# A change to a kernel

A Trainium2 kernel in raw Bass. Each change is traced through the code before it is run; then its result is given, and at the end why.

## The inputs

From the reference program:

~~~python
kernel_name = 'mk_seq_postln_d1_jaxref_r8_d81b5e'
_drawn_inputs = setup_inputs
def setup_inputs(seed: int=0):
    np.random.seed(seed)
    _w = jnp.asarray
    def _L0_attn_setup():
        import jax, jax.numpy as jnp
        import numpy as np
        D_MODEL = 128
        D_STATE = 128
        BATCH = 8
        SEQ = 512
        key = jax.random.key(seed)
        ks = jax.random.split(key, 10)
        s = 0.1
        return {'x': jax.random.normal(ks[0], (BATCH, SEQ, D_MODEL), dtype=jnp.float32), 'Wi': jax.random.normal(ks[1], (D_STATE, D_MODEL), dtype=jnp.float32) * 0.02, 'bi': jnp.zeros((D_STATE,), dtype=jnp.float32), 'Ws': jax.random.normal(ks[2], (D_STATE, D_MODEL), dtype=jnp.float32) * 0.02, 'bs': jnp.zeros((D_STATE,), dtype=jnp.float32), 'Wo': jax.random.normal(ks[3], (D_MODEL, D_STATE), dtype=jnp.float32) * 0.02, 'bo': jnp.zeros((D_MODEL,), dtype=jnp.float32), 'A': jax.random.normal(ks[4], (D_STATE, D_STATE), dtype=jnp.float32) * s, 'B': jax.random.normal(ks[5], (D_STATE, D_STATE), dtype=jnp.float32) * s, 'C': jax.random.normal(ks[6], (D_STATE, D_STATE), dtype=jnp.float32) * s}
    _L0_attn_in = _L0_attn_setup()
    def _L0_ffn_setup():
        import jax, jax.numpy as jnp
        import numpy as np
        DIM = 128
        HIDDEN = 384
        SCALE = 1.0 / 127.0
        def _dequant(w_int, dtype):
            return w_int.astype(dtype) * jnp.asarray(SCALE, dtype)
        key = jax.random.key(seed)
        k_x, k_g, k_u, k_d = jax.random.split(key, 4)
        x = jax.random.normal(k_x, (4, 256, DIM), dtype=jnp.float32)
        w_gate = jax.random.randint(k_g, (HIDDEN, DIM), -127, 128, dtype=jnp.int32)
        w_up = jax.random.randint(k_u, (HIDDEN, DIM), -127, 128, dtype=jnp.int32)
        w_down = jax.random.randint(k_d, (DIM, HIDDEN), -127, 128, dtype=jnp.int32)
        return {'x': x, 'w_gate': w_gate, 'w_up': w_up, 'w_down': w_down}
    _L0_ffn_in = _L0_ffn_setup()
    _d = {'L0_attn_x': _L0_attn_in['x'], 'L0_attn_Wi': _L0_attn_in['Wi'], 'L0_attn_bi': _L0_attn_in['bi'], 'L0_attn_Ws': _L0_attn_in['Ws'], 'L0_attn_bs': _L0_attn_in['bs'], 'L0_attn_Wo': _L0_attn_in['Wo'], 'L0_attn_bo': _L0_attn_in['bo'], 'L0_attn_A': _L0_attn_in['A'], 'L0_attn_B': _L0_attn_in['B'], 'L0_attn_C': _L0_attn_in['C'], 'L0_ffn_w_gate': _L0_ffn_in['w_gate'], 'L0_ffn_w_up': _L0_ffn_in['w_up'], 'L0_ffn_w_down': _L0_ffn_in['w_down']}
    _x0 = _d['L0_attn_x']
    _d['L0_attn_x'] = jax.random.normal(jax.random.fold_in(jax.random.key(seed), 1), (8, 512, 128), dtype=_x0.dtype)
    del _x0
    return _d
def setup_inputs(seed=0):
    import zlib
    import numpy as np
    out = dict(_drawn_inputs(seed))
    spreads = {'L0_attn_bi': (0.0, 0.1), 'L0_attn_bs': (0.0, 0.1), 'L0_attn_bo': (0.0, 0.1)}
    factors = {}
    for name, (base, spread) in spreads.items():
        noise = np.random.default_rng([zlib.crc32(name.encode()), seed]).standard_normal(out[name].shape)
        drawn = base * np.exp(spread * noise) if base else spread * noise
        out[name] = jnp.asarray(drawn.astype(out[name].dtype))
    for name, factor in factors.items():
        out[name] = (out[name] * factor).astype(out[name].dtype)
    return out
~~~

## The kernel

This version passes the check below.

~~~python
import concourse.bass as bass
from concourse import mybir
from contextlib import ExitStack
BATCH, SEQ, D, HIDDEN = 8, 512, 128, 384
STEPS = 16
BLK = STEPS * BATCH
NBLK = SEQ // STEPS
HT = HIDDEN // D
EPS = 1e-5
SCALE = 1.0 / 127.0
RSQRT_MAGIC = 0x5F3759DF - 0x40000000 - 0x00400000
NEWTON = 3
X_CHUNKS = [(0, 2 * BLK), (2 * BLK, SEQ * BATCH)]
TAIL_WARM = 8
WARM = 448
def post_ln_recurrent_block(nc, x_t, w_chain, w_out, bo_row, w_gate_up, w_down, out):
    fp32, int32 = mybir.dt.float32, mybir.dt.int32
    ALU = mybir.AluOpType
    TANH = mybir.ActivationFunctionType.Tanh
    ctx = ExitStack()
    with ctx:
        def sb(name, shape, dt=fp32):
            return ctx.enter_context(nc.sbuf_tensor(name, shape, dt))
        def bank(name):
            return ctx.enter_context(nc.psum_tensor(name, [128, 512], fp32))
        def sem(name):
            return ctx.enter_context(nc.semaphore(name))
        x_sb = sb("x_sb", [D, SEQ * BATCH])
        wc = sb("wc", [D, 4 * D + 2])
        A_T, B_T, Wi, Ws = (wc[:, i * D:(i + 1) * D] for i in range(4))
        bs_col, bi_col = wc[:, 4 * D:4 * D + 1], wc[:, 4 * D + 1:4 * D + 2]
        wo = sb("wo", [D, 2 * D])
        C, Wo_T = wo[:, 0:D], wo[:, D:2 * D]
        bo_sb = sb("bo_sb", [1, D])
        wgu_int = sb("wgu_int", [D, 2 * HIDDEN], int32)
        wd_int = sb("wd_int", [D, HT * D], int32)
        wgu = sb("wgu", [D, 2 * HIDDEN])
        wd = sb("wd", [D, HT * D])
        prev_x_T = sb("prev_x_T", [D, 2 * D])
        AWs_T, BWi_T = prev_x_T[:, 0:D], prev_x_T[:, D:2 * D]
        WoC_T = sb("WoC_T", [D, D])
        mix_x_T = sb("mix_x_T", [D, D])
        z_bias = sb("z_bias", [1, D])
        bs_wide, bi_wide = sb("bs_wide", [D, BLK]), sb("bi_wide", [D, BLK])
        out_bias = sb("out_bias", [1, D])
        warm = sb("warm", [128, 512], mybir.dt.bfloat16)
        ones = sb("ones", [128, BLK])
        ident = sb("ident", [128, 128])
        x_blk = sb("x_blk", [D, 2, BLK])
        h = sb("h", [D, 2, BLK])
        x1 = sb("x1", [BLK, 2, D])
        x1_T = sb("x1_T", [D, BLK])
        th = sb("th", [D, HT, BLK])
        gt = sb("gt", [D, HT, BLK])
        hid = sb("hid", [D, HT, BLK])
        y = sb("y", [BLK, 2, D])
        stats = sb("stats", [BLK, 2, 6])
        mv = sb("mv", [BLK, 2, 2])
        rs = sb("rs", [BLK, 2, 3])
        pre = [bank("pre_even"), bank("pre_odd")]
        mix_ps, x1T_ps, gate_ps, up_ps, down_ps = (
            bank(n) for n in ("mix_ps", "x1T_ps", "gate_ps", "up_ps", "down_ps"))
        warm_ps = bank("warm_ps")
        last_gate = [pre[0], pre[1], gate_ps]
        last_up = [up_ps, x1T_ps, mix_ps]
        wc_loaded, wo_loaded, ffn_loaded = sem("wc_loaded"), sem("wo_loaded"), sem("ffn_loaded")
        x_loaded = [sem(f"x_loaded{i}") for i in range(len(X_CHUNKS))]
        warm_ready = sem("warm_ready")
        consts_ready = sem("consts_ready")
        products = sem("products")
        wide_ready = sem("wide_ready")
        folded = sem("folded")
        weights_ready = sem("weights_ready")
        x_blk_ready = sem("x_blk_ready")
        x_blk_used = sem("x_blk_used")
        z_ready = sem("z_ready")
        h_ready = sem("h_ready")
        mix_ready = sem("mix_ready")
        x1_ready = sem("x1_ready")
        x1T_ready, x1T_copied = sem("x1T_ready"), sem("x1T_copied")
        gate_ready, up_ready = sem("gate_ready"), sem("up_ready")
        th_ready = sem("th_ready")
        hid_ready = sem("hid_ready")
        down_ready = sem("down_ready")
        y_ready = sem("y_ready")
        y_stored = [sem("y_stored_even"), sem("y_stored_odd")]
        dve_step = sem("dve_step")
        LAST = NBLK - 1
        block = ctx.enter_context(nc.Block())
        @block.sync
        def _(sp):
            sp.dma_start(wc[:], w_chain[:, :]).then_inc(wc_loaded, 16)
            sp.dma_start(wo[:], w_out[:, :]).then_inc(wo_loaded, 16)
            sp.dma_start(bo_sb[:], bo_row[:, :]).then_inc(wo_loaded, 16)
            a, b = X_CHUNKS[1]
            sp.dma_start(x_sb[:, a:b], x_t[:, a:b]).then_inc(x_loaded[1], 16)
            def store(k, parity):
                sp.wait_ge(y_ready, k + 1)
                sp.dma_start(out[bass.ds(k * BLK, BLK), :], y[:, parity, :]).then_inc(y_stored[parity], 16)
            with nc.sync.Fori(0, NBLK // 2) as j:
                store(j * 2, 0)
                store(j * 2 + 1, 1)
            for parity in range(2):
                sp.wait_ge(y_stored[parity], 16 * (NBLK // 2))
        @block.gpsimd
        def _(pool):
            nc.gpsimd.memset(ones[:], 1.0).then_inc(consts_ready, 1)
            pool.wait_ge(consts_ready, 1)
            nc.gpsimd.affine_select(out=ident[:], in_=ones[:], compare_op=ALU.is_equal, fill=0.0,
                                    base=0, pattern=[[-1, 128]],
                                    channel_multiplier=1).then_inc(consts_ready, 1)
            def copy_x(k, parity, first=False):
                if not first:
                    pool.wait_ge(x_blk_used, k - 1)
                nc.gpsimd.tensor_copy(x_blk[:, parity, :],
                                      x_sb[:, bass.ds(k * BLK, BLK)]).then_inc(x_blk_ready, 1)
            pool.wait_ge(x_loaded[0], 16)
            copy_x(0, 0, first=True)
            copy_x(1, 1, first=True)
            pool.wait_ge(x_loaded[1], 16)
            with nc.gpsimd.Fori(1, NBLK // 2) as j:
                copy_x(j * 2, 0)
                copy_x(j * 2 + 1, 1)
        @block.scalar
        def _(act):
            a, b = X_CHUNKS[0]
            act.dma_start(x_sb[:, a:b], x_t[:, a:b]).then_inc(x_loaded[0], 16)
            act.dma_start(wgu_int[:], w_gate_up[:, :]).then_inc(ffn_loaded, 16)
            act.dma_start(wd_int[:], w_down[:, :]).then_inc(ffn_loaded, 16)
            def chain_tanh(k, i, parity):
                act.wait_ge(z_ready, k * STEPS + i + 1)
                nc.scalar.activation(h[:, parity, i * BATCH:(i + 1) * BATCH],
                                     pre[parity][:, i * BATCH:(i + 1) * BATCH],
                                     TANH).then_inc(h_ready, 1)
            def gate_tanh(k, j, gate_ps=gate_ps, tile=0):
                act.wait_ge(gate_ready, k + 1 + tile)
                nc.scalar.activation(th[:, j, :], gate_ps[:, j * BLK:(j + 1) * BLK], TANH,
                                     scale=0.5).then_inc(th_ready, 1)
            def period(k, parity, ffn=True):
                for i in range(STEPS):
                    chain_tanh(k, i, parity)
                    if ffn and 12 <= i < 12 + HT:
                        gate_tanh(k - 1, i - 12)
            period(0, 0, ffn=False)
            period(1, 1)
            with nc.scalar.Fori(1, NBLK // 2 - 1) as j:
                period(j * 2, 0)
                period(j * 2 + 1, 1)
            period(LAST - 1, 0)
            period(LAST, 1)
            for j in range(HT):
                gate_tanh(LAST, j, gate_ps=last_gate[j], tile=j)
        @block.tensor
        def _(pe):
            mm = nc.tensor.matmul
            def chain_step(k, i, parity):
                at = i * BATCH
                rhs = h[:, parity, at - BATCH:at] if i else h[:, 1 - parity, BLK - BATCH:BLK]
                pe.wait_ge(h_ready, k * STEPS + i)
                mm(pre[parity][:, at:at + BATCH], A_T, rhs, start=False, stop=True,
                   skip_group_check=True).then_inc(z_ready, 1)
            def pre_x(k, parity):
                mm(pre[parity][:, 0:BLK], BWi_T, x_sb[:, bass.ds(k * BLK, BLK)],
                   start=True, stop=False, skip_group_check=True)
            def pre_prev_x(k, parity):
                mm(pre[parity][:, 0:BLK], AWs_T, x_sb[:, bass.ds(k * BLK - BATCH, BLK)],
                   start=False, stop=False, skip_group_check=True)
            def pre_bias(parity):
                mm(pre[parity][:, 0:BLK], z_bias[:], ones[0:1, :], start=False, stop=True,
                   skip_group_check=True)
            def keep_warm(columns):
                mm(warm_ps[:, 0:columns], warm[:, 0:128], warm[:, 0:columns], start=True, stop=True)
            def mix_bias():
                mm(mix_ps[:, 0:D], ones[0:1, :], out_bias[:], start=True, stop=False)
            def mix_x(k, parity):
                pe.wait_ge(x_blk_ready, k + 1)
                mm(mix_ps[:, 0:D], x_blk[:, parity, :], mix_x_T[:], start=False,
                   stop=False).then_inc(x_blk_used, 1)
            def mix_h(parity):
                mm(mix_ps[:, 0:D], h[:, parity, :], WoC_T[:], start=False,
                   stop=True).then_inc(mix_ready, 1)
            def transpose_x1(k, parity):
                pe.wait_ge(x1_ready, k + 1)
                nc.tensor.transpose(x1T_ps[:, 0:BLK], x1[:, parity, :],
                                    ident[:]).then_inc(x1T_ready, 1)
            def gate(k, j, gate_ps=gate_ps, each=False):
                pe.wait_ge(x1T_copied, k + 1)
                last = mm(gate_ps[:, j * BLK:(j + 1) * BLK], wgu[:, j * D:(j + 1) * D], x1_T[:],
                          start=True, stop=True)
                if each or j == HT - 1:
                    last.then_inc(gate_ready, 1)
            def up(j, up_ps=up_ps, each=False):
                last = mm(up_ps[:, j * BLK:(j + 1) * BLK], wgu[:, HIDDEN + j * D:HIDDEN + (j + 1) * D],
                          x1_T[:], start=True, stop=True)
                if each or j == HT - 1:
                    last.then_inc(up_ready, 1)
            def residual(k, first=False):
                if not first:
                    pe.wait_ge(y_ready, k)
                mm(down_ps[:, 0:D], x1_T[:], ident[:], start=True, stop=False)
            def down(k, j, tile=0):
                pe.wait_ge(hid_ready, k + 1 + tile)
                last = mm(down_ps[:, 0:D], hid[:, j, :], wd[:, j * D:(j + 1) * D],
                          start=False, stop=(j == HT - 1))
                if j == HT - 1:
                    last.then_inc(down_ready, 1)
            def period(k, parity, ffn_down=2, nxt=True):
                for i in range(STEPS):
                    chain_step(k, i, parity)
                    keep_warm(512 if i == 7 else WARM // 2 if i == 8 else WARM)
                    if not ffn_down and 4 <= i < 8:
                        keep_warm(192)
                    if i == 0:
                        mix_h(1 - parity)
                    if i == 1 and nxt:
                        pre_x(k + 1, 1 - parity)
                    if i == 2 and nxt:
                        pre_prev_x(k + 1, 1 - parity)
                    if i == 3 and nxt:
                        pre_bias(1 - parity)
                    if i == 4 and ffn_down:
                        residual(k - 2, first=(ffn_down == 1))
                    if 5 <= i < 5 + HT and ffn_down:
                        down(k - 2, i - 5)
                    if i == 8:
                        transpose_x1(k - 1, 1 - parity)
                        mix_bias()
                    if 9 <= i < 9 + HT:
                        gate(k - 1, i - 9)
                    if 12 <= i < 12 + HT:
                        up(i - 12)
                    if i == STEPS - 1:
                        mix_x(k, parity)
            pe.wait_ge(warm_ready, 1)
            for _ in range(6):
                keep_warm(496)
            pe.wait_ge(wc_loaded, 16)
            mm(gate_ps[:, 0:D], Wi, B_T, start=True, stop=True).then_inc(products, 1)
            mm(up_ps[:, 0:D], Ws, A_T, start=True, stop=True).then_inc(products, 1)
            pe.wait_ge(wide_ready, 2)
            mm(pre[0][:, 0:BLK], B_T, bi_wide[:], start=True, stop=False, skip_group_check=True)
            mm(pre[0][:, BATCH:BLK], A_T, bs_wide[:, 0:BLK - BATCH], start=False, stop=False,
               skip_group_check=True)
            pe.wait_ge(folded, 1)
            pe.wait_ge(x_loaded[0], 16)
            mm(pre[0][:, 0:BLK], BWi_T, x_sb[:, 0:BLK], start=False, stop=False, skip_group_check=True)
            pe.wait_ge(folded, 2)
            mm(pre[0][:, BATCH:BLK], AWs_T, x_sb[:, 0:BLK - BATCH], start=False, stop=True,
               skip_group_check=True).then_inc(z_ready, 1)
            for i in range(1, STEPS):
                chain_step(0, i, 0)
                keep_warm(WARM // 2 if i in (11, 15) else WARM)
                if i in (6, 7, 10, 12, 13, 14):
                    keep_warm(192)
                if i == 1:
                    pre_x(1, 1)
                if i == 2:
                    pre_prev_x(1, 1)
                if i == 3:
                    pe.wait_ge(consts_ready, 2)
                    mm(mix_ps[0:1, 0:D], bs_col, A_T, start=True, stop=False)
                if i == 4:
                    mm(mix_ps[0:1, 0:D], bi_col, B_T, start=False, stop=True).then_inc(products, 1)
                if i == 5:
                    pe.wait_ge(wo_loaded, 32)
                    mm(gate_ps[:, 0:D], C, Wo_T, start=True, stop=True).then_inc(products, 1)
                if i == 8:
                    pe.wait_ge(folded, 3)
                    pre_bias(1)
                if i == 9:
                    pe.wait_ge(folded, 4)
                    mm(up_ps[:, 0:D], Ws, WoC_T[:], start=True, stop=True).then_inc(products, 1)
                if i == 11:
                    mm(down_ps[0:1, 0:D], bs_col, WoC_T[:], start=True, stop=False)
                    mm(down_ps[0:1, 0:D], ones[0:1, 0:1], bo_sb[:], start=False,
                       stop=True).then_inc(products, 1)
            pe.wait_ge(folded, 6)
            mix_bias()
            mix_x(0, 0)
            pe.wait_ge(x_loaded[1], 16)
            pe.wait_ge(weights_ready, 2)
            period(1, 1, ffn_down=0)
            period(2, 0, ffn_down=1)
            period(3, 1)
            with nc.tensor.Fori(2, NBLK // 2 - 1) as j:
                period(j * 2, 0)
                period(j * 2 + 1, 1)
            period(LAST - 1, 0)
            period(LAST, 1, nxt=False)
            pe.wait_ge(h_ready, SEQ)
            mix_h(1)
            keep_warm(512)
            residual(LAST - 1)
            for j in range(HT):
                down(LAST - 1, j)
            for _ in range(TAIL_WARM):
                keep_warm(512)
            transpose_x1(LAST, 1)
            keep_warm(512)
            keep_warm(512)
            for j in range(HT):
                gate(LAST, j, gate_ps=last_gate[j], each=True)
            for j in range(HT):
                up(j, up_ps=last_up[j], each=True)
            keep_warm(512)
            residual(LAST)
            for j in range(HT):
                down(LAST, j, tile=j)
        @block.vector
        def _(dve):
            class Counter:
                at = 0
            def signal(ins):
                Counter.at = Counter.at + 1
                ins.then_inc(dve_step, 1)
                return Counter.at
            def scratch(n):
                return mv[:, n, 0:1], mv[:, n, 1:2], rs[:, n, 0:1], rs[:, n, 1:2], rs[:, n, 2:3]
            def ln_stats(v, n):
                return signal(nc.vector.bn_stats(stats[:, n, :], v))
            def ln_moments(n, before):
                dve.wait_ge(dve_step, before)
                if not isinstance(before, int):
                    nc.vector.nop(nofuse=True)
                return signal(nc.vector.bn_aggr(mv[:, n, :], stats[:, n, :]))
            def ln_half(n, before):
                mean, var, nh, r, t = scratch(n)
                dve.wait_ge(dve_step, before)
                return signal(nc.vector.tensor_scalar(nh, var, EPS, -0.5, ALU.add, ALU.mult))
            def ln_guess(n, before):
                mean, var, nh, r, t = scratch(n)
                dve.wait_ge(dve_step, before)
                return signal(nc.vector.tensor_scalar(r.bitcast(int32), nh.bitcast(int32), -0.5,
                                                      float(RSQRT_MAGIC), ALU.mult, ALU.add))
            def ln_square(n, before):
                mean, var, nh, r, t = scratch(n)
                dve.wait_ge(dve_step, before)
                return signal(nc.vector.scalar_tensor_tensor(out=t, in0=r, scalar=nh, in1=r,
                                                             op0=ALU.mult, op1=ALU.mult))
            def ln_improve(n, before):
                mean, var, nh, r, t = scratch(n)
                dve.wait_ge(dve_step, before)
                return signal(nc.vector.scalar_tensor_tensor(out=r, in0=t, scalar=1.5, in1=r,
                                                             op0=ALU.add, op1=ALU.mult))
            def ln_out(dst, v, n, before, done):
                mean, var, nh, r, t = scratch(n)
                dve.wait_ge(dve_step, before)
                nc.vector.tensor_scalar(dst, v, mean, r, ALU.subtract, ALU.mult).then_inc(done, 1)
            def ln_root(n, at):
                at = ln_guess(n, ln_half(n, ln_moments(n, at)))
                for _ in range(NEWTON):
                    at = ln_improve(n, ln_square(n, at))
                return at
            assert NEWTON == 3
            LN_OPS = 4 + 2 * NEWTON
            def norm1(k, parity):
                dve.wait_ge(mix_ready, k + 1)
                v = mix_ps[:, 0:D]
                ln_out(x1[:, parity, :], v, 0, ln_root(0, ln_stats(v, 0)), x1_ready)
            def copy_x1T(k):
                dve.wait_ge(x1T_ready, k + 1)
                nc.vector.tensor_copy(x1_T[:], x1T_ps[:, 0:BLK]).then_inc(x1T_copied, 1)
            def tiles(ps):
                return ps[:, 0:HT * BLK].rearrange("p (j n) -> p j n", j=HT)
            def hidden(k):
                dve.wait_ge(th_ready, HT * (k + 1))
                gated = signal(nc.vector.scalar_tensor_tensor(
                    out=gt[:], in0=th[:], scalar=1.0, in1=tiles(gate_ps), op0=ALU.add, op1=ALU.mult))
                dve.wait_ge(dve_step, gated)
                dve.wait_ge(up_ready, k + 1)
                nc.vector.tensor_tensor(hid[:], gt[:], tiles(up_ps), ALU.mult).then_inc(hid_ready, 1)
            def last_gated(j):
                dve.wait_ge(th_ready, HT * LAST + j + 1)
                return signal(nc.vector.scalar_tensor_tensor(
                    out=gt[:, j, :], in0=th[:, j, :], scalar=1.0,
                    in1=last_gate[j][:, j * BLK:(j + 1) * BLK], op0=ALU.add, op1=ALU.mult))
            def last_hidden(j, gated):
                dve.wait_ge(dve_step, gated)
                dve.wait_ge(up_ready, LAST + 1 + j)
                nc.vector.tensor_tensor(hid[:, j, :], gt[:, j, :],
                                        last_up[j][:, j * BLK:(j + 1) * BLK],
                                        ALU.mult).then_inc(hid_ready, 1)
            def norm2(k, parity, stored=None):
                dve.wait_ge(down_ready, k + 1)
                v = down_ps[:, 0:D]
                root = ln_root(1, ln_stats(v, 1))
                if stored is not None:
                    dve.wait_ge(y_stored[parity], stored * 16)
                ln_out(y[:, parity, :], v, 1, root, y_ready)
            nc.vector.memset(warm[:], 0.0).then_inc(warm_ready, 1)
            dve.wait_ge(consts_ready, 2)
            dve.wait_ge(wc_loaded, 16)
            nc.vector.tensor_scalar(bi_wide[:], ones[:], bi_col, None, ALU.mult).then_inc(wide_ready, 1)
            nc.vector.tensor_scalar(bs_wide[:], ones[:], bs_col, None, ALU.mult).then_inc(wide_ready, 1)
            dve.wait_ge(products, 1)
            nc.vector.tensor_copy(BWi_T, gate_ps[:, 0:D]).then_inc(folded, 1)
            dve.wait_ge(products, 2)
            nc.vector.tensor_copy(AWs_T, up_ps[:, 0:D]).then_inc(folded, 1)
            dve.wait_ge(products, 3)
            nc.vector.tensor_copy(z_bias[:], mix_ps[0:1, 0:D]).then_inc(folded, 1)
            dve.wait_ge(products, 4)
            nc.vector.tensor_copy(WoC_T[:], gate_ps[:, 0:D]).then_inc(folded, 1)
            dve.wait_ge(products, 5)
            nc.vector.tensor_tensor(mix_x_T[:], ident[:], up_ps[:, 0:D], ALU.add).then_inc(folded, 1)
            dve.wait_ge(products, 6)
            nc.vector.tensor_copy(out_bias[:], down_ps[0:1, 0:D]).then_inc(folded, 1)
            dve.wait_ge(ffn_loaded, 32)
            nc.vector.tensor_scalar(wgu[:], wgu_int[:], SCALE, None, ALU.mult).then_inc(weights_ready, 1)
            nc.vector.tensor_scalar(wd[:], wd_int[:], SCALE, 0.5, ALU.mult, ALU.mult).then_inc(weights_ready, 1)
            norm1(0, 0)
            copy_x1T(0)
            hidden(0)
            norm1(1, 1)
            copy_x1T(1)
            norm2(0, 0)
            hidden(1)
            norm1(2, 0)
            copy_x1T(2)
            norm2(1, 1)
            hidden(2)
            ahead = Counter.at
            per_period = 2 * LN_OPS + 1
            def period(k, parity, stored):
                norm1(k - 1, 1 - parity)
                copy_x1T(k - 1)
                norm2(k - 2, parity, stored)
                hidden(k - 1)
            with nc.vector.Fori(2, NBLK // 2) as j:
                Counter.at = (j - 2) * (2 * per_period) + ahead
                period(j * 2, 0, j - 1)
                period(j * 2 + 1, 1, j - 1)
            Counter.at = ahead + (NBLK - 4) * per_period
            dve.wait_ge(mix_ready, LAST + 1)
            v = mix_ps[:, 0:D]
            first = ln_guess(0, ln_half(0, ln_moments(0, ln_stats(v, 0))))
            first = ln_improve(0, ln_square(0, first))
            first = ln_square(0, first)
            dve.wait_ge(down_ready, LAST)
            w = down_ps[:, 0:D]
            second = ln_stats(w, 1)
            first = ln_improve(0, first)
            second = ln_moments(1, second)
            first = ln_square(0, first)
            second = ln_half(1, second)
            first = ln_improve(0, first)
            second = ln_guess(1, second)
            ln_out(x1[:, 1, :], v, 0, first, x1_ready)
            second = ln_improve(1, ln_square(1, second))
            second = ln_square(1, second)
            copy_x1T(LAST)
            second = ln_improve(1, second)
            second = ln_improve(1, ln_square(1, second))
            dve.wait_ge(y_stored[0], 16 * (NBLK // 2 - 1))
            ln_out(y[:, 0, :], w, 1, second, y_ready)
            gated = [last_gated(0), last_gated(1)]
            last_hidden(0, gated[0])
            gated += [last_gated(2)]
            last_hidden(1, gated[1])
            last_hidden(2, gated[2])
            norm2(LAST, 1, NBLK // 2 - 1)
def kernel(L0_attn_x, L0_attn_Wi, L0_attn_bi, L0_attn_Ws, L0_attn_bs, L0_attn_Wo, L0_attn_bo,
           L0_attn_A, L0_attn_B, L0_attn_C, L0_ffn_w_gate, L0_ffn_w_up, L0_ffn_w_down):
    import numpy as np
    import concourse.bacc as bacc
    from concourse.bass_utils import run_bass_kernel_spmd
    cat = np.concatenate
    arrays = {
        "x_t": np.ascontiguousarray(np.transpose(L0_attn_x, (2, 1, 0))).reshape(D, SEQ * BATCH),
        "w_chain": cat([np.transpose(L0_attn_A), np.transpose(L0_attn_B), L0_attn_Wi, L0_attn_Ws,
                        np.reshape(L0_attn_bs, (D, 1)), np.reshape(L0_attn_bi, (D, 1))], axis=1),
        "w_out": cat([L0_attn_C, np.transpose(L0_attn_Wo)], axis=1),
        "bo_row": np.reshape(L0_attn_bo, (1, D)),
        "w_gate_up": cat([np.transpose(L0_ffn_w_gate), np.transpose(L0_ffn_w_up)], axis=1),
        "w_down": np.transpose(np.reshape(np.transpose(L0_ffn_w_down), (HT, D, D)), (1, 0, 2)).reshape(D, HT * D),
    }
    arrays = {n: np.ascontiguousarray(a) for n, a in arrays.items()}
    nc = bacc.Bacc("TRN2", target_bir_lowering=False, num_devices=1)
    ins = [nc.dram_tensor(n, a.shape, mybir.dt.from_np(a.dtype), kind="ExternalInput").ap()
           for n, a in arrays.items()]
    out = nc.dram_tensor("out", (SEQ * BATCH, D), mybir.dt.float32, kind="ExternalOutput").ap()
    post_ln_recurrent_block(nc, *ins, out)
    r = run_bass_kernel_spmd(nc, [arrays], core_ids=[0])
    rows = r.results[0]["out"]
    return np.ascontiguousarray(np.transpose(np.reshape(rows, (SEQ, BATCH, D)), (1, 0, 2)))
~~~

## The check

Each version is built for the chip and then run in the instruction-level simulator with its race detector on. The run must end, and the outputs must be finite and agree with the reference within bounds. A version can fail by a data race, a semaphore race, a deadlock, NaN or inf, wrong values, a read of memory that it has not written, or a refusal by the build. The simulator fills memory that was never written with NaN and refuses most reads of bytes that still belong to an earlier tile.

## Change 1, to the kernel above

~~~diff
--- before.py
+++ after.py
@@ -31,7 +31,7 @@
         bs_col, bi_col = wc[:, 4 * D:4 * D + 1], wc[:, 4 * D + 1:4 * D + 2]
         wo = sb("wo", [D, 2 * D])
         C, Wo_T = wo[:, 0:D], wo[:, D:2 * D]
-        bo_sb = sb("bo_sb", [1, D])
+        bo_sb = sb("bo_sb", [D, D])
         wgu_int = sb("wgu_int", [D, 2 * HIDDEN], int32)
         wd_int = sb("wd_int", [D, HT * D], int32)
         wgu = sb("wgu", [D, 2 * HIDDEN])
@@ -40,11 +40,12 @@
         AWs_T, BWi_T = prev_x_T[:, 0:D], prev_x_T[:, D:2 * D]
         WoC_T = sb("WoC_T", [D, D])
         mix_x_T = sb("mix_x_T", [D, D])
-        z_bias = sb("z_bias", [1, D])
+        z_bias = sb("z_bias", [D, D])
         bs_wide, bi_wide = sb("bs_wide", [D, BLK]), sb("bi_wide", [D, BLK])
-        out_bias = sb("out_bias", [1, D])
+        out_bias = sb("out_bias", [D, D])
         warm = sb("warm", [128, 512], mybir.dt.bfloat16)
         ones = sb("ones", [128, BLK])
+        row0 = sb("row0", [128, BLK])
         ident = sb("ident", [128, 128])
         x_blk = sb("x_blk", [D, 2, BLK])
         h = sb("h", [D, 2, BLK])
@@ -67,6 +68,7 @@
         x_loaded = [sem(f"x_loaded{i}") for i in range(len(X_CHUNKS))]
         warm_ready = sem("warm_ready")
         consts_ready = sem("consts_ready")
+        bo_cleared = sem("bo_cleared")
         products = sem("products")
         wide_ready = sem("wide_ready")
         folded = sem("folded")
@@ -91,7 +93,8 @@
         def _(sp):
             sp.dma_start(wc[:], w_chain[:, :]).then_inc(wc_loaded, 16)
             sp.dma_start(wo[:], w_out[:, :]).then_inc(wo_loaded, 16)
-            sp.dma_start(bo_sb[:], bo_row[:, :]).then_inc(wo_loaded, 16)
+            sp.wait_ge(bo_cleared, 1)
+            sp.dma_start(bo_sb[0:1, :], bo_row[:, :]).then_inc(wo_loaded, 16)
             a, b = X_CHUNKS[1]
             sp.dma_start(x_sb[:, a:b], x_t[:, a:b]).then_inc(x_loaded[1], 16)
             def store(k, parity):
@@ -109,6 +112,10 @@
             nc.gpsimd.affine_select(out=ident[:], in_=ones[:], compare_op=ALU.is_equal, fill=0.0,
                                     base=0, pattern=[[-1, 128]],
                                     channel_multiplier=1).then_inc(consts_ready, 1)
+            nc.gpsimd.affine_select(out=row0[:], in_=ones[:], compare_op=ALU.is_equal, fill=0.0,
+                                    base=0, pattern=[[0, BLK]],
+                                    channel_multiplier=1).then_inc(consts_ready, 1)
+            nc.gpsimd.memset(bo_sb[:], 0.0).then_inc(bo_cleared, 1)
             def copy_x(k, parity, first=False):
                 if not first:
                     pool.wait_ge(x_blk_used, k - 1)
@@ -166,12 +173,12 @@
                 mm(pre[parity][:, 0:BLK], AWs_T, x_sb[:, bass.ds(k * BLK - BATCH, BLK)],
                    start=False, stop=False, skip_group_check=True)
             def pre_bias(parity):
-                mm(pre[parity][:, 0:BLK], z_bias[:], ones[0:1, :], start=False, stop=True,
+                mm(pre[parity][:, 0:BLK], z_bias[:], row0[:], start=False, stop=True,
                    skip_group_check=True)
             def keep_warm(columns):
                 mm(warm_ps[:, 0:columns], warm[:, 0:128], warm[:, 0:columns], start=True, stop=True)
             def mix_bias():
-                mm(mix_ps[:, 0:D], ones[0:1, :], out_bias[:], start=True, stop=False)
+                mm(mix_ps[:, 0:D], row0[:], out_bias[:], start=True, stop=False)
             def mix_x(k, parity):
                 pe.wait_ge(x_blk_ready, k + 1)
                 mm(mix_ps[:, 0:D], x_blk[:, parity, :], mix_x_T[:], start=False,
@@ -257,22 +264,22 @@
                 if i == 2:
                     pre_prev_x(1, 1)
                 if i == 3:
-                    pe.wait_ge(consts_ready, 2)
-                    mm(mix_ps[0:1, 0:D], bs_col, A_T, start=True, stop=False)
+                    mm(mix_ps[:, 0:D], bs_wide[:], A_T, start=True, stop=False)
                 if i == 4:
-                    mm(mix_ps[0:1, 0:D], bi_col, B_T, start=False, stop=True).then_inc(products, 1)
+                    mm(mix_ps[:, 0:D], bi_wide[:], B_T, start=False, stop=True).then_inc(products, 1)
                 if i == 5:
                     pe.wait_ge(wo_loaded, 32)
                     mm(gate_ps[:, 0:D], C, Wo_T, start=True, stop=True).then_inc(products, 1)
                 if i == 8:
+                    pe.wait_ge(consts_ready, 3)
                     pe.wait_ge(folded, 3)
                     pre_bias(1)
                 if i == 9:
                     pe.wait_ge(folded, 4)
                     mm(up_ps[:, 0:D], Ws, WoC_T[:], start=True, stop=True).then_inc(products, 1)
                 if i == 11:
-                    mm(down_ps[0:1, 0:D], bs_col, WoC_T[:], start=True, stop=False)
-                    mm(down_ps[0:1, 0:D], ones[0:1, 0:1], bo_sb[:], start=False,
+                    mm(down_ps[:, 0:D], bs_wide[:], WoC_T[:], start=True, stop=False)
+                    mm(down_ps[:, 0:D], row0[:], bo_sb[:], start=False,
                        stop=True).then_inc(products, 1)
             pe.wait_ge(folded, 6)
             mix_bias()
@@ -397,13 +404,13 @@
             dve.wait_ge(products, 2)
             nc.vector.tensor_copy(AWs_T, up_ps[:, 0:D]).then_inc(folded, 1)
             dve.wait_ge(products, 3)
-            nc.vector.tensor_copy(z_bias[:], mix_ps[0:1, 0:D]).then_inc(folded, 1)
+            nc.vector.tensor_copy(z_bias[:], mix_ps[:, 0:D]).then_inc(folded, 1)
             dve.wait_ge(products, 4)
             nc.vector.tensor_copy(WoC_T[:], gate_ps[:, 0:D]).then_inc(folded, 1)
             dve.wait_ge(products, 5)
             nc.vector.tensor_tensor(mix_x_T[:], ident[:], up_ps[:, 0:D], ALU.add).then_inc(folded, 1)
             dve.wait_ge(products, 6)
-            nc.vector.tensor_copy(out_bias[:], down_ps[0:1, 0:D]).then_inc(folded, 1)
+            nc.vector.tensor_copy(out_bias[:], down_ps[:, 0:D]).then_inc(folded, 1)
             dve.wait_ge(ffn_loaded, 32)
             nc.vector.tensor_scalar(wgu[:], wgu_int[:], SCALE, None, ALU.mult).then_inc(weights_ready, 1)
             nc.vector.tensor_scalar(wd[:], wd_int[:], SCALE, 0.5, ALU.mult, ALU.mult).then_inc(weights_ready, 1)
~~~

### Trace

1. The diff, hunk by hunk.
   - `bo_sb` goes from `[1, D]` to `[D, D]`.
   - `z_bias` and `out_bias` go to `[D, D]`, and `row0` `[128, BLK]` is new.
   - Semaphore `bo_cleared` is new.
   - SP: `sp.wait_ge(bo_cleared, 1)`, then the DMA goes to `bo_sb[0:1, :]`.
   - Pool: an `affine_select` into `row0` (third `consts_ready` increment) and a `memset` of `bo_sb` (`bo_cleared`).
   - PE: `pre_bias` and `mix_bias` contract 128 rows against `row0[:]`.
   - PE prologue: i=3, 4 and 11 use `bs_wide`, `bi_wide`, `row0` and full `bo_sb`, writing all 128 partitions of `mix_ps` and `down_ps`. The wait `consts_ready, 2` at i=3 is gone, and `consts_ready, 3` appears at i=8.
   - DVE: the copies into `z_bias` and `out_bias` take all partitions.

2. Pool order. `memset(ones)` brings `consts_ready` to 1, and `pool.wait_ge(consts_ready, 1)` follows. The `ident` select reads `ones` and raises it to 2; the `row0` select reads `ones` and raises it to 3. Both selects come after that wait, so `ones` is complete for each. They write different buffers and neither reads the other's output. The Trainium skill's GPSIMD reference warns that consecutive Pool instructions are no barrier between Q7 cores; here nothing after the wait reads what another Pool instruction wrote after it. `memset(bo_sb)` reads nothing.

3. Can the `row0` increment satisfy `dve.wait_ge(consts_ready, 2)` before `ident` is complete? Both increments hang on instructions of one queue, and the skill describes the GPSIMD queue as strict FIFO per Q7. An instruction completes when all eight cores are done, and each core finishes its share of `ident` before starting `row0`. The second instruction therefore cannot complete on all cores earlier than the first. Value 2 means `ident` is done, value 3 means `row0` is done, and no other engine increments this semaphore.

4. Contents of `row0`. In the `ident` select, `pattern=[[-1, 128]]` with multiplier 1 tests p - n == 0 and keeps 1. With `pattern=[[0, BLK]]` the test is p == 0 for every n in 0..127. Row 0 is all ones and rows 1..127 take `fill=0.0`. The zero step belongs to the affine expression, not to an address of the output, so each output element is still named once. The shape is 128 by 128 on both sides.

5. `bo_sb`. Pool zeroes 128 by 128 and increments `bo_cleared`. SP waits for 1, then issues the `[1, 128]` DMA into row 0. Write after write on row 0 is ordered by that wait, since the semaphore wait happens on the issuing sequencer. PE waits `wo_loaded, 32` at i=5, the total of two DMAs of 16, so both must be complete. The zeros in rows 1..127 reach PE through the same chain: memset, `bo_cleared`, SP wait, DMA, `wo_loaded`. The read at i=11 comes later on PE.

6. Does the new SP wait close a cycle? Before `bo_cleared`, Pool waits only on its own `consts_ready` 1. SP has already issued `wc` and `wo`. The second x chunk now queues behind the wait; Pool needs `x_loaded[1]` only after `copy_x(1, 1, first=True)`, long after the memset. PE waits for `x_loaded[1]` after the prologue. There is no cycle.

7. The removed PE wait at i=3. It guarded `ones` or `ident` for PE. At i=3 and i=4 PE reads `bs_wide`, `bi_wide`, `A_T` and `B_T`. The wide tensors are covered by `pe.wait_ge(wide_ready, 2)` before the step loop, the others by `wc_loaded`. The first `row0` read is `pre_bias(1)` at i=8, directly behind `pe.wait_ge(consts_ready, 3)`. `ident` is first read by PE in `transpose_x1` of `period(1, ...)`, behind the same wait. PE no longer reads `ones` at all.

8. Values in `mix_ps` at i=3 and 4. `bs_wide[:]` is D by 128 with every column `bs`. Its transpose times `A_T` gives 128 identical rows of A·bs; i=4 adds B·bi. The first has `start=True` over four quadrants and the second accumulates on the same columns. Nothing else writes `mix_ps` between them, since the steps go to `pre[...]` and `warm_ps`. `products` rises to 3 at i=4 as before.

9. `z_bias` copy. DVE waits `products, 3`, copies `[128, 128]` from `mix_ps` to `z_bias`, and raises `folded` to 3. `pre_bias(1)` at i=8 waits `folded, 3`. Output element (m, n) sums over k `z_bias[k, m] * row0[k, n]`, which leaves `z_bias[0, m]`: the bias for every column. All 128 rows of `z_bias` are written and finite, so the zero rows add exact zeros. Group flags are unchanged.

10. `down_ps` at i=11. `bs_wide.T @ WoC_T` gives each row WoC·bs. `WoC_T` is guarded by `folded, 4` at i=9. The second matmul gives `row0[0, m] * bo_sb[0, n]` = bo[n] for all m. `products` becomes 6; DVE copies `[:, 0:D]` to `out_bias` and `folded` becomes 6. `mix_bias` waits `folded, 6` and yields `out_bias[0, n]` at each token. The sum is again the original bias.

11. Bank traffic on the widened outputs. DVE's `mix_ps` read finishes before `folded` 3, and PE's next `mix_ps` write follows `folded, 6`. DVE's `down_ps` read finishes at `folded` 6; `residual(0)` in `period(2, 0)` comes after that wait. The wider footprint has no other reader, because `norm1` and `norm2` start later on DVE.

12. Later use. `mix_bias` in middle periods, for example k=16 at i=8, and the last at k=31 read `row0` and `out_bias`, which nobody rewrites. `mix_ps` there still follows the earlier DVE read: `transpose_x1` waits `x1_ready` just before it. `row0` adds 512 bytes per partition; widened one-row tensors already reserved their bytes on all partitions, so space is not at issue.

13. Operand rules. The matmul operands are fp32 SBUF from partition 0 with K=128, M=128, N=128 into one bank. DVE copies have one PSUM input. Pool touches only SBUF. The DMA shapes are `[1, 128]` on both sides.

14. Weighing. No fault emerges. The riskiest new access is PE's read of `bo_sb[:]` at i=11, with zeros from Pool and row 0 from the DMA; `sp.wait_ge(bo_cleared, 1)` together with `pe.wait_ge(wo_loaded, 32)` closes it. `row0` is closed by `pe.wait_ge(consts_ready, 3)`. The forecast is a pass, with slight doubt left for the builder's treatment of the zero-step select pattern.

Verdict before the run: it passes the check (chance of passing: 93 in 100).

### Result

The version passed the check. It also gave the right result on a Trainium2 chip.

## Why change 1 passed

A near version failed with a data race:

~~~text
RaceCondition: Single-core race (core 0)
READ(row0) without proper synchronization with prior op WRITE(row0) which is Pool instruction #9, but this READ is only synchronized with Pool instructions through #8.
Prior Instruction I-94 :  PL TensorScalarAffineSelect out=[dt.float32@row0_set:[[128, 128], [1, 128]]] in=[R[Pool_zero], dt.float32@ones_set:[[128, 128], [1, 128]]] base=0 pattern=[[0, 128]] channel_multiplier=1 compare_op=AluOpType.is_equal fill_value=nan  update:S[consts_ready]++1
[cut]
~~~

From that version to this one:

~~~diff
--- before.py
+++ after.py
@@ -108,5 +108,4 @@
         @block.gpsimd
         def _(pool):
-            nc.gpsimd.memset(bo_sb[:], 0.0).then_inc(bo_cleared, 1)
             nc.gpsimd.memset(ones[:], 1.0).then_inc(consts_ready, 1)
             pool.wait_ge(consts_ready, 1)
@@ -117,4 +116,5 @@
                                     base=0, pattern=[[0, BLK]],
                                     channel_multiplier=1).then_inc(consts_ready, 1)
+            nc.gpsimd.memset(bo_sb[:], 0.0).then_inc(bo_cleared, 1)
             def copy_x(k, parity, first=False):
                 if not first:
@@ -272,4 +272,5 @@
                     mm(gate_ps[:, 0:D], C, Wo_T, start=True, stop=True).then_inc(products, 1)
                 if i == 8:
+                    pe.wait_ge(consts_ready, 3)
                     pe.wait_ge(folded, 3)
                     pre_bias(1)
@@ -279,5 +280,4 @@
                 if i == 11:
                     mm(down_ps[:, 0:D], bs_wide[:], WoC_T[:], start=True, stop=False)
-                    pe.wait_ge(consts_ready, 3)
                     mm(down_ps[:, 0:D], row0[:], bo_sb[:], start=False,
                        stop=True).then_inc(products, 1)
~~~

It could most easily have broken at the first PE read of `row0`, in `pre_bias(1)` at i == 8. Before this change the row of ones came from `ones`, the first Pool write. Now it comes from `row0`, whose select makes the third `consts_ready` increment.

The wait on `folded` does not reach that far. `pe.wait_ge(folded, 3)` follows DVE work that began behind `dve.wait_ge(consts_ready, 2)`, so it covers `ones` and `ident` only. The added `pe.wait_ge(consts_ready, 3)` directly before it orders the `row0` write before the read, and before all later reads in `mix_bias` and at i == 11.

The near version had that wait only at i == 11, three steps after `pre_bias(1)`. Its message names the `row0` select as Pool instruction #9 and a READ synchronized only through #8. That fits the reach of value 2. The printed part does not name the reader; by the code it is `pre_bias(1)`, the only `row0` read ahead of that wait. The move of the `bo_sb` memset bears on the order too. In the passing version `pe.wait_ge(wo_loaded, 32)` at i == 5 follows, through SP and `bo_cleared`, a memset queued behind the `row0` select; in the near version that memset came first, so the chain stopped short of `row0`. No run separates the two edits.

The rule comes from the message and the code: with no barrier between, a reader on another engine needs a wait that covers the write of the bytes it reads, before its first read. The Trainium skill says likewise that engines synchronize only through semaphores.

The trace in hindsight. The forecast was right. Step 7 decided it: it found that the first `row0` read is `pre_bias(1)` at i == 8, directly behind `pe.wait_ge(consts_ready, 3)`. Step 3 supports it by showing that value 3 means the `row0` select is complete.

Recounted: `consts_ready` reaches 3, `products` 6, `folded` 6, `wo_loaded` 32, and `row0` takes 512 bytes per partition. 

Step 14 calls the `bo_sb` read the riskiest access, while the near version failed on `row0`; the trace closes both. The doubt left there about the zero-step select pattern is settled by the passing check and by the right result on the chip. No step rested on left-out lines.

To carry over. When an operand is switched to a constant buffer written later on another engine, find the first read in the reader's program order and check that a wait before it covers the write of that buffer; a wait chain through a third engine reaches only as far as that engine waited.
